# A change to a kernel

A Trainium2 kernel in raw Bass. Each change is traced through the code before it is run; then its result is given, and at the end why.

## The inputs

From the reference program:

~~~python
kernel_name = 'mk_hybrid_d1_jaxref_r8_3d8558'
~~~

The reference program's inputs, by name, type and shape:

~~~text
L0_attn_a_x: float32 [2, 2048, 128]
L0_attn_a_wq: float32 [1, 128, 128]
L0_attn_a_wk: float32 [1, 128, 128]
L0_attn_a_wv: float32 [1, 128, 128]
L0_attn_a_wo: float32 [1, 128, 128]
L0_attn_b_Wq: float32 [128, 1024]
L0_attn_b_Wk: float32 [128, 1024]
L0_attn_b_Wv: float32 [128, 1024]
L0_attn_b_Wf: float32 [128, 1024]
L0_attn_b_Wb: float32 [128, 16]
L0_attn_b_A_log: float32 [16]
L0_attn_b_dt_bias: float32 [1024]
L0_attn_b_Wg: float32 [128, 1024]
L0_attn_b_bg: float32 [1024]
L0_attn_b_Wo: float32 [1024, 128]
L0_attn_b_norm_w: float32 [64]
L0_ffn_W_r: float32 [128, 128]
L0_ffn_W_k: float32 [128, 128]
L0_ffn_W_v: float32 [128, 128]
L0_ffn_mu_r: float32 [128]
L0_ffn_mu_k: float32 [128]
~~~

## The kernel

This version passes the check below. Parts that the changes do not touch are left out, as marked.

~~~python
from contextlib import ExitStack
import numpy as np
import concourse.bass as bass
from concourse import mybir
F32 = mybir.dt.float32
F32R = mybir.dt.float32r
ALU = mybir.AluOpType
ACT = mybir.ActivationFunctionType
AX = mybir.AxisListType
P = 128
B, T, C = 2, 2048, 128
NT = T // P
GT = 4
G = GT * P
NG = T // G
H, D = 16, 64
HD = H * D
NP = H // 2
# ... lines 19 to 29 left out
def qkv_phase(nc, io, X, const, qk_hi, qk_lo, V):
    ctx = ExitStack()
    with ctx:
        sb = lambda name, shape, dt=F32: ctx.enter_context(nc.sbuf_tensor("qkv_" + name, shape, dt))
# ... lines 34 to 53 left out
        xt_ps = ctx.enter_context(nc.psum_tensor("qkv_xt_ps", [P, G], F32))
        pr_ps = [ctx.enter_context(nc.psum_tensor(f"qkv_pr_ps{k}", [P, G], F32)) for k in range(4)]
        v_ps = ctx.enter_context(nc.psum_tensor("qkv_v_ps", [P, G], F32))
# ... lines 57 to 84 left out
        def _(eng):
# ... lines 86 to 96 left out
            def rotated(i, b, r):
# ... lines 98 to 102 left out
                at = (r * B + b) * T + i * G
# ... lines 104 to 118 left out
        def _(eng):
# ... lines 120 to 128 left out
            def normalize(i, b):
                g = 2 * i + b
                eng.wait_ge(rstd_step, 2 * g + 2)
                for j in range(GT):
                    eng.tensor_scalar(xn[:, b, j * P:(j + 1) * P], X[:, bass.ds(tile_of(i, b, j), 1), :],
                                      mv[:, b, j, 0:1], rstd[:, b, j:j + 1], ALU.subtract, ALU.mult).then_inc(xn_ready, 1)
# ... lines 135 to 137 left out
            def products(i, b, r, first=False):
# ... lines 139 to 141 left out
                for k, (prod, table) in enumerate(((by_cos, cos), (by_sin, sin))):
                    eng.wait_ge(pr_full[2 * r + k], g + 1)
                    eng.tensor_tensor(prod[:, r, :], pr_ps[2 * r + k][:, :], table[:, bass.ds(i * G, G)],
                                      ALU.mult).then_inc(pr_read[2 * r + k], 1)
# ... lines 146 to 164 left out
        def _(eng):
            eng.wait_ge(loaded_w, 16)
            eng.activation(w_hi[:, :, :], w[:, 0:4, :], ACT.Copy).then_inc(w_hi_ready, 1)
            def copy_x(g, b):
                eng.wait_ge(xt_full, g + 1)
                eng.activation(xT[:, b, :], xt_ps[:, :], ACT.Copy).then_inc(xt_copied, 1)
                eng.activation(x_hi[:, b, :], xt_ps[:, :], ACT.Copy).then_inc(xt_copied, 1)
            def high_part(i, b, r):
                eng.wait_ge(rot_ready[r], 2 * i + b + 1)
                at = (r * B + b) * T + i * G
                eng.activation(qk_hi[:, bass.ds(at, G)], rot[:, r, :], ACT.Copy).then_inc(rot_hi[r], 1)
# ... lines 176 to 191 left out
        def _(eng):
            eng.wait_ge(loaded_const, 16)
            def turn_x(g, b, first=False):
                if not first:
                    eng.wait_ge(xt_copied, 2 * g)
                for j in range(GT):
                    eng.wait_ge(xn_ready, GT * g + j + 1)
                    mm = eng.transpose(xt_ps[:, j * P:(j + 1) * P], xn[:, b, j * P:(j + 1) * P], ident)
                mm.then_inc(xt_full, 1)
            def values(g, b, first=False):
# ... lines 202 to 204 left out
                for j in range(GT):
                    mm = eng.matmul(v_ps[:, j * P:(j + 1) * P], xT[:, b, j * P:(j + 1) * P], w[:, 4, :], start=True, stop=True)
                mm.then_inc(v_full, 1)
# ... lines 208 to 231 left out
def attention_phase(nc, io, X, const, qk_hi, qk_lo, V, w5_hi, w5_lo):
    ctx = ExitStack()
    with ctx:
        sb = lambda name, shape, dt=F32: ctx.enter_context(nc.sbuf_tensor("at_" + name, shape, dt))
# ... lines 236 to 250 left out
        s_ps = ctx.enter_context(nc.psum_tensor("at_s_ps", [P, T], F32))
        t_ps = [ctx.enter_context(nc.psum_tensor(f"at_t_ps{k}", [P, G], F32)) for k in range(2)]
        o_ps = [ctx.enter_context(nc.psum_tensor(f"at_o_ps{k}", [P, G], F32)) for k in range(2)]
# ... lines 254 to 270 left out
        BLK = [sum(blocks(m) for m in range(n)) for n in range(NT + 1)]
# ... lines 272 to 304 left out
        def _(eng):
            eng.dma_start(wo[:, :], io["wo"]).then_inc(wo_loaded, 16)
            for k in range(5):
                if k >= 2:
                    eng.wait_ge(w5_lo_done, k - 1)
                eng.dma_start(w5_raw[:, k % 2, :], io["w5"][:, k * HD:(k + 1) * HD]).then_inc(w5_loaded[k % 2], 16)
        @block.gpsimd
        def _(eng):
            def bring_q(b, n):
# ... lines 314 to 319 left out
                at = b * T + n * P
                eng.tensor_copy(q_hi[:, n % 2, :], qk_hi[:, bass.ds(at, P)]).then_inc(q_here, 1)
                eng.tensor_copy(q_lo[:, n % 2, :], qk_lo[:, bass.ds(at, P)]).then_inc(q_here, 1)
# ... lines 323 to 335 left out
        def _(eng):
            eng.wait_ge(wo_loaded, 16)
            eng.sem_inc(o_full, CREDIT)
            for j in range(NG):
                eng.sem_inc(s_full[j], CREDIT)
            def scores(b, n):
                N = b * NT + n
                eng.wait_ge(q_here, 2 * N + 2)
                for j in scored(n):
                    used = BLK[n - 1] + j + 1 if n >= 1 and j < blocks(n - 1) else 0
                    eng.wait_ge(exp_ready, b * BLK[NT] + used + CREDIT)
                    width = G if j < n // GT else max(2 * P, (n % GT + 1) * P)
                    at = (B + b) * T + j * G
                    out = s_ps[:, j * G:j * G + width]
                    k_hi, k_lo = qk_hi[:, bass.ds(at, width)], qk_lo[:, bass.ds(at, width)]
                    eng.matmul(out, q_hi[:, n % 2, :], k_hi, start=True, stop=False)
                    eng.matmul(out, q_lo[:, n % 2, :], k_hi, start=False, stop=False)
                    eng.matmul(out, q_hi[:, n % 2, :], k_lo, start=False, stop=True).then_inc(s_full[j], 1)
# ... lines 354 to 357 left out
            def transposes(b, n, j):
# ... lines 359 to 361 left out
                for t in range(min(GT, n + 1 - j * GT)):
                    mm = eng.transpose(bank[:, t * P:(t + 1) * P], probs[:, n % 2, (j * GT + t) * P:(j * GT + t + 1) * P], ident)
                mm.then_inc(full, 1)
            def values(b, n, j):
# ... lines 366 to 373 left out
                for t in range(min(GT, n + 1 - j * GT)):
                    kt = j * GT + t
                    mm = eng.matmul(o_ps[n % 2][:, 0:P], probsT[:, (BLK[n] + j) % 2, t * P:(t + 1) * P],
                                    V[:, bass.ds(b * NT + kt, 1), :], start=(kt == 0), stop=(kt == n))
                    if kt == n:
                        mm.then_inc(o_full, 1)
                    elif t == GT - 1:
                        mm.then_inc(pv_used, 1)
# ... lines 382 to 390 left out
            with eng.Fori(0, B) as b:
                scores(b, 0)
                for n in range(NT + 2):
                    last = blocks(n) if n < NT else 0
# ... lines 395 to 407 left out
        def _(eng):
            def maxima(b, n):
                N = b * NT + n
                last = n // GT
                for j in scored(n):
                    eng.wait_ge(s_full[j], b * BANK[j][NT] + BANK[j][n] + 1 + CREDIT)
                    if j == last:
                        diag = s_ps[:, n * P:(n + 1) * P]
                        eng.tensor_tensor(diag, diag, causal, ALU.add).then_inc(masked, 1)
                        eng.wait_ge(masked, N + 1)
                    end = min((j + 1) * G, (n + 1) * P)
                    eng.tensor_reduce(top[:, n % 2, j:j + 1], s_ps[:, j * G:end], AX.X, ALU.max).then_inc(top_ready, 1)
# ... lines 420 to 422 left out
                eng.tensor_scalar(ntop[:, n % 2, 1:2], ntop[:, n % 2, 0:1], 1.0 / C, None, ALU.mult).then_inc(ntop_step, 1)
            def sum_rows(b, n):
                N = b * NT + n
                eng.wait_ge(exp_ready, b * BLK[NT] + BLK[n + 1] + CREDIT)
                eng.tensor_reduce(total[:, n % 2, 0:1], psums[:, n % 2, 0:blocks(n)], AX.X, ALU.add).then_inc(total_step, 1)
# ... lines 428 to 433 left out
            def residual(b, n):
# ... lines 435 to 437 left out
                eng.tensor_tensor(xt, t_ps[k][:, 0:P].rearrange("p (t c) -> p t c", t=1), xt, ALU.add).then_inc(t_read[k], 1)
            for k in range(2):
                eng.sem_inc(t_read[k], CREDIT)
            with eng.Fori(0, B) as b:
                maxima(b, 0)
                for n in range(NT + 2):
                    last = blocks(n) if n < NT else 0
# ... lines 445 to 455 left out
        def _(eng):
            def exponentials(b, n):
# ... lines 458 to 464 left out
                for j in range(blocks(n)):
                    end = min((j + 1) * G, (n + 1) * P)
                    eng.activation(probs[:, n % 2, j * G:end], s_ps[:, j * G:end], ACT.Exp, bias=ntop[:, n % 2, 1:2],
                                   scale=1.0 / C, accum_out=psums[:, n % 2, j:j + 1]).then_inc(exp_ready, 1)
            def scale_o(b, n):
# ... lines 470 to 472 left out
                eng.activation(o_n[:, n % 2, :], o_ps[n % 2][:, 0:P], ACT.Copy, scale=total[:, n % 2, 1:2]).then_inc(o_ready, 1)
            eng.sem_inc(exp_ready, CREDIT)
            eng.sem_inc(o_ready, CREDIT)
# ... lines 476 to 483 left out
class Tile:
    def __init__(self, i, off):
        self.i, self.off = i, off
        self.m = 2 * i + off
        self.b = off % 2
        self.n = i + off // 2
        self.x = (off % 2) * NT + i + off // 2
    def later(self, k):
        return Tile(self.i, self.off + k)
    def count(self, per_tile, k=0):
        return 2 * per_tile * self.i + per_tile * self.off + k
def ffn_weights(nc, io, sb, sem):
# ... lines 496 to 505 left out
    with nc.Block() as block:
# ... lines 507 to 511 left out
        def _(eng):
            eng.wait_ge(loaded, 32)
            eng.tensor_scalar(rest[:, :], mu[:, :], -1.0, 1.0, ALU.mult, ALU.add).then_inc(rest_ready, 1)
            eng.tensor_scalar(wk[:, 0, :], w[:, 1, :], mu[:, 1:2], None, ALU.mult).then_inc(scaled, 1)
            eng.wait_ge(rest_ready, 1)
            eng.tensor_scalar(wk[:, 1, :], w[:, 1, :], rest[:, 1:2], None, ALU.mult).then_inc(scaled, 1)
            eng.tensor_scalar(wr[:, 0, :], w[:, 0, :], mu[:, 0:1], None, ALU.mult).then_inc(scaled, 1)
            eng.tensor_scalar(wr[:, 1, :], w[:, 0, :], rest[:, 0:1], None, ALU.mult).then_inc(scaled, 1)
            eng.tensor_scalar(wv[:, :], w[:, 2, :], 0.5, None, ALU.mult).then_inc(scaled, 1)
# ... lines 521 to 529 left out
def ffn_phase(nc, X, const, weights, name, out=None):
    wr, wk_hi, wk_lo, wv = weights
    ctx = ExitStack()
    with ctx:
        sb = lambda what, shape, dt=F32: ctx.enter_context(nc.sbuf_tensor(name + what, shape, dt))
        sem = lambda what: ctx.enter_context(nc.semaphore(name + what))
        psum = lambda what: ctx.enter_context(nc.psum_tensor(name + what, [P, G], F32))
# ... lines 537 to 554 left out
        o_ps = [psum(f"o_ps{b}") for b in range(2)]
# ... lines 556 to 570 left out
        def exists(g):
            return not isinstance(g.m, int) or 0 <= g.m < GROUPS
# ... lines 573 to 587 left out
        def _(eng):
# ... lines 589 to 592 left out
            def rstds(g):
                eng.wait_ge(moments_ready, g.count(1, 1))
                eng.tensor_tensor(rstd[:, g.b, :], mv[:, g.b, :, 1], eps[:, :], ALU.add).then_inc(rstd_step, 1)
# ... lines 596 to 608 left out
        def _(eng):
            eng.sem_inc(gated_ready, AHEAD)
            def moments(g):
                for j in range(GT):
                    mm = eng.bn_stats(stats[:, g.b, j, :], X[:, bass.ds(g.b * NT + g.n * GT + j, 1), :])
                mm.then_inc(stats_ready, 1)
                eng.wait_ge(stats_ready, g.count(1, 1))
                eng.memset(held[:, :], 0.0)
                for j in range(GT):
                    mm = eng.bn_aggr(mv[:, g.b, j, :], stats[:, g.b, j, :])
                mm.then_inc(moments_ready, 1)
            def normalize(g):
                eng.wait_ge(rstd_step, g.count(2, 2))
                if late(g):
                    eng.wait_ge(xt_full, g.count(1, -1))
                for j in range(GT):
                    eng.tensor_scalar(xn[:, g.b, j * P:(j + 1) * P], X[:, bass.ds(g.b * NT + g.n * GT + j, 1), :],
                                      mv[:, g.b, j, 0:1], rstd[:, g.b, j:j + 1], ALU.subtract, ALU.mult).then_inc(xn_ready, 1)
            def output(g):
                eng.wait_ge(r_ready, g.count(1, AHEAD + 1))
                eng.wait_ge(o_full, g.count(1, AHEAD + 1))
                eng.scalar_tensor_tensor(gated[:, g.b, :], r_tanh[:, g.b, :], 1.0, o_ps[g.b][:, :], ALU.add, ALU.mult).then_inc(gated_ready, 1)
                eng.wait_ge(gated_ready, g.count(1, AHEAD + 1))
                eng.tensor_tensor(tokens(g), gated[:, g.b, :].rearrange("p (t c) -> p t c", t=GT), tokens(g), ALU.add).then_inc(x_ready, 1)
# ... lines 633 to 639 left out
            moments(Tile(0, 0))
            run_slots(eng, slot)
        @block.scalar
        def _(eng):
            eng.sem_inc(r_ready, AHEAD)
            eng.sem_inc(k_pos_ready, AHEAD)
            eng.wait_ge(set_up, 3)
            def copy_x(g):
                eng.wait_ge(xt_full, g.count(1, 1))
                if late(g):
                    eng.wait_ge(k_full, g.count(1, -1))
                    eng.wait_ge(r_full, g.count(1, -1))
                    eng.activation(xT[:, g.b, 0:1], xT[:, g.b, G:G + 1], ACT.Copy).then_inc(carried, 1)
                    eng.wait_ge(carried, g.count(1, -1))
                eng.activation(xT[:, g.b, 1:1 + G], xt_ps[g.b][:, :], ACT.Copy).then_inc(xt_ready, 1)
                eng.wait_ge(xt_ready, g.count(1, 1))
                eng.activation(x_hi[:, g.b, :], xT[:, g.b, :], ACT.Copy).then_inc(hi_ready, 1)
# ... lines 657 to 666 left out
            def slot(g):
                if exists(g):
                    copy_x(g)
                if exists(g.later(-1)):
                    tanh(g.later(-1))
                    square(g.later(-1))
            run_slots(eng, slot)
        @block.tensor
        def _(eng):
            eng.sem_inc(o_full, AHEAD)
            def turn(g):
                if late(g):
                    eng.wait_ge(xt_ready, g.count(1, -1))
                for j in range(GT):
                    eng.wait_ge(xn_ready, g.count(GT, j + 1))
                    mm = eng.transpose(xt_ps[g.b][:, j * P:(j + 1) * P], xn[:, g.b, j * P:(j + 1) * P], ident)
                mm.then_inc(xt_full, 1)
            def keys(g):
                eng.wait_ge(lo_ready, g.count(1, 1))
                eng.wait_ge(k_pos_ready, g.count(1, AHEAD - 1))
                for shift in range(2):
# ... lines 688 to 690 left out
                    mm = eng.matmul(k_ps[g.b][:, :], wk_hi[:, shift, :], lo, start=False, stop=(shift == 1))
                mm.then_inc(k_full, 1)
            def receptance(g):
                eng.wait_ge(xt_ready, g.count(1, 1))
                eng.wait_ge(r_ready, g.count(1, AHEAD - 1))
                for j in range(GT):
                    ps = r_ps[g.b][:, j * P:(j + 1) * P]
                    eng.matmul(ps, xT[:, g.b, 1 + j * P:1 + (j + 1) * P], wr[:, 0, :], start=True, stop=False)
                    mm = eng.matmul(ps, xT[:, g.b, j * P:(j + 1) * P], wr[:, 1, :], start=False, stop=True)
                mm.then_inc(r_full, 1)
            def values(g):
                eng.wait_ge(k_act_ready, g.count(1, 1))
                eng.wait_ge(gated_ready, g.count(1, AHEAD - 1))
                for j in range(GT):
                    mm = eng.matmul(o_ps[g.b][:, j * P:(j + 1) * P], k_act[:, g.b, j * P:(j + 1) * P], wv[:, :], start=True, stop=True)
                mm.then_inc(o_full, 1)
            def slot(g):
                if exists(g):
                    turn(g)
                if exists(g.later(-1)):
                    receptance(g.later(-1))
                if exists(g.later(-2)):
                    values(g.later(-2))
                if exists(g.later(-1)):
                    keys(g.later(-1))
            run_slots(eng, slot)
PROJ = [("q", 0), ("f", 0), ("k", 0), ("f", 1), ("q", 1), ("g", 0), ("k", 1), ("g", 1), ("v", 0), ("v", 1)]
TURN = {job: k for k, job in enumerate(
    [("qT", 0), ("kT", 0), ("qT", 1), ("kT", 1), ("qk", 0), ("qk", 1), ("qk", 2), ("qk", 3), ("oT", 0), ("oT", 1)])}
NTURN = len(TURN)
def linear_phase(nc, io, X, const, w5_hi, w5_lo):
    ctx = ExitStack()
    with ctx:
        sb = lambda what, shape, dt=F32: ctx.enter_context(nc.sbuf_tensor("la_" + what, shape, dt))
        sem = lambda what: ctx.enter_context(nc.semaphore("la_" + what))
        psum = lambda what: ctx.enter_context(nc.psum_tensor("la_" + what, [P, G], F32))
        ident = const[:, C_IDENT:C_IDENT + P]
        w_beta = sb("w_beta", [P, H])
        w_out = sb("w_out", [P, NP, P])
        norm_w = sb("norm_w", [P, 1])
        bias_f = sb("bias_f", [P, HD])
        bias_g = sb("bias_g", [P, HD])
        rate = sb("rate", [P, H])
        rate_col = sb("rate_col", [P, NP])
        decay = sb("decay", [P, H, P])
        decay_q = sb("decay_q", [P, NP, P])
        decay_k = sb("decay_k", [P, H])
        decay_s = sb("decay_s", [P, NP])
        mhalf = sb("mhalf", [P, H])
        ones = sb("ones", [P, H])
# ... lines 741 to 747 stand in the diff
        xn = sb("xn", [P, 2, P])
        xT = sb("xT", [P, 2, P])
        x_hi = sb("x_hi", [P, 2, P], F32R)
        x_lo = sb("x_lo", [P, 2, P], F32R)
        f = sb("f", [P, 2, HD])
        gate = sb("gate", [P, 2, HD])
        q = sb("q", [P, 2, HD])
        k = sb("k", [P, 2, HD])
        v = sb("v", [P, 2, HD])
        sq_q = sb("sq_q", [P, HD])
        sq_k = sb("sq_k", [P, HD])
        sq_u = sb("sq_u", [P, HD])
        ssq = sb("ssq", [P, 2, H])
# ... lines 761 to 768 stand in the diff
        pT = sb("pT", [P, H, P])
        u = sb("u", [P, HD])
        ssu = sb("ssu", [P, H])
        scale = sb("scale", [P, 2, H])
        og = sb("og", [P, HD])
        oT = sb("oT", [P, NP, P])
        pr_ps = [psum(f"pr_ps{r}") for r in range(2)]
        t_ps = [psum(f"t_ps{r}") for r in range(2)]
        o_ps = [psum(f"o_ps{r}") for r in range(2)]
        m_ps = psum("m_ps")
        s_ps = psum("s_ps")
        loaded = sem("loaded")
        names = ("rate_step rate_ready set_up decay_exp decay_ready w_out_ready stats_ready moments_ready rstd_step xn_ready x_turned "
                 "xt_ready xlo_ready beta_full beta_ready fb_ready gb_ready f_ready g_ready "
                 "qsq_ready ksq_ready usq_ready qsq_summed ksq_summed ssq_ready ssk_ready ssu_ready coef_step vb_ready kd_ready faded_ready qd_ready "
                 "o_full u_ready state_full state_ready ug_ready scale_step og_ready y_full x_ready").split()
# ... lines 785 to 787 left out
        def by_head(ap):
            return ap.rearrange("p (h d) -> p h d", d=D)
        def over_d(ap):
            return ap.unsqueeze(2).broadcast_to([P, H, D])
# ... lines 792 to 794 left out
        def projected(eng, tl, kind, half):
            bank, before = proj(tl, (kind, half))
            eng.wait_ge(pr_read[bank], before + 1)
        def turn(tl, job):
            step = tl.later(1) if job[0] == "oT" else tl
            at = NTURN * step.off + TURN[job]
            absent = 2
            if isinstance(step.i, int) and step.m == 0 and TURN[job] < TURN["oT", 0]:
                absent = 0
            if isinstance(step.i, int) and step.m == B * NT:
                absent += TURN["oT", 0]
            return at % 2, NTURN * step.i + at // 2 - absent // 2
        with nc.Block() as block:
            @block.sync
            def _(eng):
                eng.dma_start(w_beta[:, :], io["wb"]).then_inc(loaded, 16)
                eng.dma_start(w_out[:, :, :], io["w_out"].rearrange("(r p) m -> p r m", p=P)).then_inc(loaded, 16)
                for half in range(2):
                    rows = slice(half * D, (half + 1) * D)
                    eng.dma_start(norm_w[rows, :], io["norm_w"].rearrange("(d o) -> d o", o=1)).then_inc(loaded, 16)
                    eng.dma_start(rate_col[rows, :], io["a_log_pairs"][half:half + 1, :].broadcast_to([D, NP])).then_inc(loaded, 16)
                for row, where, n_ in (("dt_bias", bias_f, HD), ("bg", bias_g, HD), ("a_log", rate, H)):
                    src = io[row].rearrange("(o n) -> o n", o=1).broadcast_to([P, n_])
                    eng.dma_start(where[:, :], src).then_inc(loaded, 16)
            @block.gpsimd
            def _(eng):
# ... lines 821 to 823 left out
                eng.memset(state[:, :, :, :], 0.0).then_inc(s["set_up"], 1)
            @block.vector
            def _(eng):
                eng.wait_ge(loaded, 16 * 9)
                eng.tensor_scalar(w_out[:, :, :], w_out[:, :, :], norm_w[:, 0:1], 4.0, ALU.mult, ALU.mult).then_inc(s["w_out_ready"], 1)
                eng.tensor_scalar(bias_f[:, :], bias_f[:, :], -1.0, None, ALU.mult).then_inc(s["w_out_ready"], 1)
                eng.wait_ge(s["rate_step"], 2)
                for r in (rate, rate_col):
                    eng.tensor_scalar(r[:, :], r[:, :], 1e30, -1.0, ALU.min, ALU.mult).then_inc(s["rate_ready"], 1)
                for h in range(H):
                    eng.wait_ge(s["decay_exp"], h + 1)
                    eng.tensor_tensor(decay[:, h, :], decay[:, h, :], const[:, C_STRICT:C_STRICT + P], ALU.mult).then_inc(s["decay_ready"], 1)
            @block.scalar
            def _(eng):
# ... lines 838 to 841 left out
                for h in range(H):
                    eng.activation(decay[:, h, :], const[:, C_LAG:C_LAG + P], ACT.Exp, scale=rate[:, h:h + 1]).then_inc(s["decay_exp"], 1)
                for r in range(NP):
                    eng.activation(decay_q[:, r, :], const[:, C_TPOS:C_TPOS + P], ACT.Exp, scale=rate_col[:, r:r + 1]).then_inc(s["decay_exp"], 1)
# ... lines 846 to 859 stand in the diff
            def turn_x(tl):
                if not isinstance(tl.m, int) or tl.m >= 3:
                    eng.wait_ge(s["x_ready"], tl.count(1, -2))
                elif tl.m == 2:
                    eng.wait_ge(s["beta_ready"], 1)
                elif tl.m == 1:
                    eng.wait_ge(s["xt_ready"], 2)
                eng.wait_ge(s["xn_ready"], tl.count(1, 1))
                eng.transpose(m_ps[:, 0:P], xn[:, tl.b, :], ident).then_inc(s["x_turned"], 1)
            def project(tl, job):
# ... lines 870 to 873 left out
                eng.wait_ge(pr_read[bank], before)
                col = PROJ.index(job) * G
                hi, lo = w5_hi[:, col:col + G], w5_lo[:, col:col + G]
# ... lines 877 to 884 stand in the diff
                eng.matmul(m_ps[:, 0:H], xT[:, tl.b, :], w_beta[:, :], start=True, stop=True).then_inc(s["beta_full"], 1)
            def turning(tl, job):
                bank, before = turn(tl, job)
# ... lines 888 to 892 left out
            def turn_qk(tl, job):
                kind, half = job
                projected(eng, tl, kind[0], half)
                ps, full = turning(tl, job)
                src = (q if kind == "qT" else k)[:, tl.b, :]
                for r in range(4):
                    pair = 4 * half + r
                    mm = eng.transpose(ps[:, r * P:(r + 1) * P], src[:, pair * P:(pair + 1) * P], ident)
                mm.then_inc(full, 1)
            def scores(tl, n_):
                banks = [turning(tl, ("qk", 2 * n_ + odd)) for odd in range(2)]
                for r in range(4):
                    for odd, (ps, full) in enumerate(banks):
                        rows, pair = slice(odd * D, (odd + 1) * D), 4 * n_ + r
# ... lines 907 to 927 stand in the diff
                    for pair in range(4 * half, 4 * half + 4):
                        at = (pair % 4) * P
                        eng.matmul(o_ps[half][:, at:at + P], qdT[:, pair, :], state[:, tl.b, pair, :], start=True, stop=False,
# ... lines 931 to 937 stand in the diff
                if half == 0:
                    eng.wait_ge(s["og_ready"], tl.count(1, 1))
                ps, full = turning(tl, ("oT", half))
                for r in range(4):
                    pair = 4 * half + r
                    mm = eng.transpose(ps[:, r * P:(r + 1) * P], og[:, pair * P:(pair + 1) * P], ident)
                mm.then_inc(full, 1)
            def project_out(tl):
                turned(tl, ("oT", 0))
                turned(tl, ("oT", 1))
                eng.wait_ge(s["x_ready"], tl.count(1, 1))
                eng.wait_ge(s["beta_ready"], min(tl.m + 3, LAST + 1) if isinstance(tl.m, int) else tl.count(1, 3))
# ... lines 950 to 977 stand in the diff
            project_out(Tile(0, LAST))
        @block.vector
        def _(eng):
            def layer_norm(tl):
                eng.bn_stats(stats[:, tl.b, :], X[:, bass.ds(tl.x, 1), :]).then_inc(s["stats_ready"], 1)
                eng.wait_ge(s["stats_ready"], tl.count(1, 1))
                eng.memset(held[:, :], 0.0)
                eng.bn_aggr(mv[:, tl.b, :], stats[:, tl.b, :]).then_inc(s["moments_ready"], 1)
            def normalize(tl):
                eng.wait_ge(s["rstd_step"], tl.count(2, 2))
                eng.tensor_scalar(xn[:, tl.b, :], X[:, bass.ds(tl.x, 1), :], mv[:, tl.b, 0:1], rstd[:, tl.b:tl.b + 1],
                                  ALU.subtract, ALU.mult).then_inc(s["xn_ready"], 1)
            def add_bias(tl, job):
                bank, before = proj(tl, job)
                eng.wait_ge(pr_full[bank], before + 1)
                kind, half = job
                where, bias, ready = (f, bias_f, s["fb_ready"]) if kind == "f" else (gate, bias_g, s["gb_ready"])
                part = slice(half * G, (half + 1) * G)
                if half == 0 and (not isinstance(tl.m, int) or tl.m >= 1):
                    if kind == "f":
                        eng.wait_ge(s["u_ready"], tl.count(2, -2))
                    else:
                        eng.wait_ge(s["ug_ready"], tl.count(1, -1))
                eng.tensor_tensor(where[:, tl.b, part], pr_ps[bank][:, :], bias[:, part], ALU.add).then_inc(pr_read[bank], 1)
            def decayed(tl, n_):
                bank, before = turn(tl, ("qk", n_))
                eng.wait_ge(t_full[bank], before + 1)
                if n_ == 0:
                    eng.wait_ge(s["o_full"], tl.count(2))
                heads = slice(8 * (n_ // 2) + n_ % 2, 8 * (n_ // 2) + 8, 2)
                eng.tensor_tensor(pT[:, heads, :], t_ps[bank][:, :].rearrange("p (h t) -> p h t", h=4),
                                  decay[:, heads, :], ALU.mult).then_inc(t_read[bank], 1)
            def gate_o(tl):
                for half in range(2):
                    part = slice(half * G, (half + 1) * G)
                    eng.wait_ge(s["o_full"], tl.count(2, half + 1))
                    eng.wait_ge(s["f_ready"], tl.count(1, 1))
                    eng.scalar_tensor_tensor(u[:, part], f[:, tl.b, part], 1.0, o_ps[half][:, :], ALU.add, ALU.mult).then_inc(s["u_ready"], 1)
            def new_state(tl):
                eng.wait_ge(s["state_full"], tl.count(1, 1))
                eng.wait_ge(s["faded_ready"], tl.count(1, 1))
                for half in range(2):
# ... lines 1020 to 1026 stand in the diff
            def guard(tl, where, summed, factor, ready):
                eng.wait_ge(s[summed], tl.count(1, 1))
                eng.tensor_scalar(where, where, L2_EPS ** 2, factor, ALU.max, ALU.mult).then_inc(s[ready], 1)
            def gate_u(tl):
                eng.wait_ge(s["g_ready"], tl.count(1, 1))
                eng.wait_ge(s["usq_ready"], tl.count(1, 1))
                eng.scalar_tensor_tensor(u[:, :], gate[:, tl.b, :], 1.0, u[:, :], ALU.add, ALU.mult).then_inc(s["ug_ready"], 1)
            def residual(tl):
# ... lines 1035 to 1087 stand in the diff
            residual(end)
        @block.scalar
        def _(eng):
            def copy_x(tl):
                eng.wait_ge(s["x_turned"], tl.count(1, 1))
                eng.activation(xT[:, tl.b, :], m_ps[:, 0:P], ACT.Copy).then_inc(s["xt_ready"], 1)
                eng.activation(x_hi[:, tl.b, :], m_ps[:, 0:P], ACT.Copy).then_inc(s["xt_ready"], 1)
            def silu(tl, job):
                bank, before = proj(tl, job)
                kind, half = job
                eng.wait_ge(pr_full[bank], before + 1)
                where = {"q": q, "k": k, "v": v}[kind]
                eng.activation(where[:, tl.b, half * G:(half + 1) * G], pr_ps[bank][:, :], ACT.Silu).then_inc(pr_read[bank], 1)
# ... lines 1101 to 1103 left out
            def copy_turned(tl, job, where):
                bank, before = turn(tl, job)
                half = job[1]
                eng.wait_ge(t_full[bank], before + 1)
                eng.activation(where[:, 4 * half:4 * half + 4, :], t_ps[bank][:, :].rearrange("p (r t) -> p r t", r=4),
# ... lines 1109 to 1112 left out
            def square_q(tl):
                projected(eng, tl, "q", 1)
                if not isinstance(tl.m, int) or tl.m >= 1:
                    eng.wait_ge(s["qsq_summed"], tl.count(1))
                eng.activation(sq_q[:, :], q[:, tl.b, :], ACT.Square).then_inc(s["qsq_ready"], 1)
            def square_k(tl):
                projected(eng, tl, "k", 1)
                if not isinstance(tl.m, int) or tl.m >= 1:
                    eng.wait_ge(s["ksq_summed"], tl.count(1))
                eng.activation(sq_k[:, :], k[:, tl.b, :], ACT.Square).then_inc(s["ksq_ready"], 1)
# ... lines 1123 to 1154 stand in the diff
            copy_x(start)
            copy_x(Tile(0, 1))
            for job in PROJ:
                if job[0] in "qkv":
                    silu(start, job)
# ... lines 1160 to 1167 stand in the diff
            copy_turned(end, ("oT", 0), oT)
            copy_turned(end, ("oT", 1), oT)
        @block.gpsimd
        def _(eng):
            def inverse_root(tl):
                eng.wait_ge(s["moments_ready"], tl.count(1, 1))
                eng.tensor_tensor(rstd[:, tl.b:tl.b + 1], mv[:, tl.b, 1:2], eps[:, :], ALU.add).then_inc(s["rstd_step"], 1)
                eng.wait_ge(s["rstd_step"], tl.count(2, 1))
                eng.tensor_tensor(rstd[:, tl.b:tl.b + 1], rstd[:, tl.b:tl.b + 1], mhalf[:, 0:1], ALU.pow).then_inc(s["rstd_step"], 1)
# ... lines 1177 to 1179 left out
            def coefficients(tl):
                b = tl.b
                eng.wait_ge(s["beta_ready"], tl.count(1, 1))
                eng.tensor_tensor(beta[:, b, :], beta[:, b, :], ones[:, :], ALU.add).then_inc(s["coef_step"], 1)
                eng.wait_ge(s["ssk_ready"], tl.count(1, 1))
# ... lines 1185 to 1202 stand in the diff
                eng.wait_ge(t_read[bank], before + 1)
                eng.tensor_tensor(qdT[:, :, :], qT[:, :, :], decay_q[:, :, :], ALU.mult).then_inc(s["qd_ready"], 1)
            def scale_u(tl):
                b = tl.b
                eng.wait_ge(s["ssu_ready"], tl.count(1, 1))
                eng.tensor_tensor(scale[:, b, :], ssq[:, b, :], ssu[:, :], ALU.add).then_inc(s["scale_step"], 1)
                eng.wait_ge(s["scale_step"], tl.count(2, 1))
                eng.tensor_tensor(scale[:, b, :], scale[:, b, :], mhalf[:, :], ALU.pow).then_inc(s["scale_step"], 1)
# ... lines 1211 to 1233 stand in the diff
    ctx = ExitStack()
    with ctx:
        sb = lambda name, shape, dt=F32: ctx.enter_context(nc.sbuf_tensor(name, shape, dt))
        X = sb("X", [P, B * NT, C])
        const = sb("const", [P, C_WIDTH])
        w5_hi = sb("w5_hi", [P, 5 * HD], F32R)
        w5_lo = sb("w5_lo", [P, 5 * HD], F32R)
# ... lines 1241 to 1250 left out
def constants():
# ... lines 1252 to 1260 left out
    half = C // 2
    freqs = np.power(np.float32(ROTARY_BASE), -np.arange(half, dtype=np.float32) / np.float32(half)).astype(np.float32)
# ... lines 1263 to 1265 left out
def kernel(**inputs):
# ... lines 1267 to 1274 left out
    arrays = {
# ... lines 1276 to 1283 left out
        "w5": np.concatenate([big[kind][:, half * G:(half + 1) * G] for kind, half in PROJ], axis=1),
# ... lines 1285 to 1288 left out
        "a_log_pairs": a["L0_attn_b_A_log"].reshape(NP, 2).T,
# ... lines 1290 to 1299 left out
~~~

## The check

Each version is built for the chip and then run in the instruction-level simulator with its race detector on. The run must end, and the outputs must be finite and agree with the reference within bounds. A version can fail by a data race, a semaphore race, a deadlock, NaN or inf, wrong values, a read of memory that it has not written, or a refusal by the build. The simulator fills memory that was never written with NaN and refuses most reads of bytes that still belong to an earlier tile. The race detector takes semaphore waits and drains, with what follows from them, as order. Queue order serves between TensorE's matmuls and transposes, except in the row-tile case below; on another engine it does not order a compute instruction's write after an earlier compute instruction's read, whatever the distance. It also counts as data races, when nothing orders them, two engines on one PSUM bank and 32-partition quadrant, reads included; two matmuls from different row tiles of one tiling mode into one bank and quadrant; and two Pool instructions in which different Q7 cores both read or both write the same 16 partitions, the cores being counted from each operand's start partition. A wait on an engine's compute instruction covers its earlier compute instructions. Most reads of SBUF or PSUM bytes last written under another tensor's name are refused, padding included.

## Change 1, to the kernel above

~~~diff
--- before.py
+++ after.py
@@ -741,7 +741,7 @@
         eps = sb("eps", [P, 1])
         held = sb("held", [P, 1])
         state = sb("state", [P, 2, NP, P])
-        faded = sb("faded", [P, 2, NP, P])
+        faded = sb("faded", [P, NP, P])
         stats = sb("stats", [P, 2, 6])
         mv = sb("mv", [P, 2, 2])
         rstd = sb("rstd", [P, 2])
@@ -761,8 +761,8 @@
         ssk = sb("ssk", [P, 2, H])
         beta = sb("beta", [P, 2, H])
         coef = sb("coef", [P, 2, H])
-        vb = sb("vb", [P, HD])
-        kd = sb("kd", [P, HD])
+        vb = sb("vb", [P, 2, HD])
+        kd = sb("kd", [P, 2, HD])
         qT = sb("qT", [P, NP, P])
         kT = sb("kT", [P, NP, P])
         qdT = sb("qdT", [P, NP, P])
@@ -846,14 +846,17 @@
                 eng.activation(decay_k[:, :], rate[:, :], ACT.Exp, scale=const[:, C_LEFT:C_LEFT + 1]).then_inc(s["decay_exp"], 1)
                 eng.activation(decay_s[:, :], rate_col[:, :], ACT.Exp, scale=float(P)).then_inc(s["decay_exp"], 1)
         LAST = B * NT - 1
+        STATE_START = 2
+        def exists(tl):
+            return not isinstance(tl.m, int) or 0 <= tl.m <= LAST
         def run_steps(eng, step):
-            step(Tile(0, 0), first=True)
-            loops = (LAST - 2) // 2
+            step(Tile(0, 0))
+            loops = (LAST - 3) // 2
             with eng.Fori(0, loops) as i:
                 step(Tile(i, 1))
                 step(Tile(i, 2))
             for m in range(2 * loops + 1, LAST + 1):
-                step(Tile(0, m), ahead=m + 2 <= LAST, last=m == LAST)
+                step(Tile(0, m))
         block = ctx.enter_context(nc.Block())
         @block.tensor
         def _(eng):
@@ -877,8 +880,8 @@
                 eng.matmul(pr_ps[bank][:, :], x_hi[:, tl.b, :], hi, start=True, stop=False)
                 eng.matmul(pr_ps[bank][:, :], x_hi[:, tl.b, :], lo, start=False, stop=False)
                 eng.matmul(pr_ps[bank][:, :], x_lo[:, tl.b, :], hi, start=False, stop=True).then_inc(pr_full[bank], 1)
-            def betas(tl, ahead):
-                if ahead:
+            def betas(tl):
+                if exists(tl.later(1)):
                     eng.wait_ge(s["xt_ready"], tl.count(2, 4))
                 else:
                     eng.wait_ge(s["x_ready"], tl.count(1, -1))
@@ -907,21 +910,20 @@
                         mm = eng.matmul(ps[:, r * P:(r + 1) * P], kT[rows, pair, :], qT[rows, pair, :], start=True, stop=True)
                         if r == 3:
                             mm.then_inc(full, 1)
-            def update(tl, first):
+            def update(tl):
                 eng.wait_ge(s["kd_ready"], tl.count(1, 1))
                 eng.wait_ge(s["vb_ready"], tl.count(1, 1))
-                if not first:
-                    eng.wait_ge(s["state_ready"], tl.count(2))
+                eng.wait_ge(s["state_ready"], tl.count(2, STATE_START))
                 for h in range(H):
                     rows, cols = slice((h % 2) * D, (h % 2 + 1) * D), slice(h * D, (h + 1) * D)
-                    mm = eng.matmul(s_ps[rows, (h // 2) * D:(h // 2 + 1) * D], kd[:, cols], vb[:, cols], start=True, stop=True)
+                    mm = eng.matmul(s_ps[rows, (h // 2) * D:(h // 2 + 1) * D], kd[:, tl.b, cols], vb[:, tl.b, cols], start=True, stop=True)
                 mm.then_inc(s["state_full"], 1)
-            def attend(tl, first):
+            def attend(tl):
                 eng.wait_ge(s["qd_ready"], tl.count(1, 1))
-                if not first:
-                    eng.wait_ge(s["state_ready"], tl.count(2))
+                eng.wait_ge(s["vb_ready"], tl.count(1, 1))
+                eng.wait_ge(s["state_ready"], tl.count(2, STATE_START - 2))
                 for half in range(2):
-                    if not first:
+                    if exists(tl.later(-1)):
                         eng.wait_ge(s["u_ready"], tl.count(2, half - 1))
                     turned(tl, ("qk", 2 * half))
                     turned(tl, ("qk", 2 * half + 1))
@@ -931,7 +933,7 @@
                                    skip_group_check=True)
                         for h in (2 * pair, 2 * pair + 1):
                             at = (h % 8) * D
-                            mm = eng.matmul(o_ps[half][:, at:at + D], pT[:, h, :], vb[:, h * D:(h + 1) * D], start=False, stop=True,
+                            mm = eng.matmul(o_ps[half][:, at:at + D], pT[:, h, :], vb[:, tl.b, h * D:(h + 1) * D], start=False, stop=True,
                                             skip_group_check=True)
                     mm.then_inc(s["o_full"], 1)
             def turn_o(tl, half):
@@ -950,28 +952,28 @@
                 for pair in range(NP):
                     mm = eng.matmul(m_ps[:, 0:P], oT[:, pair, :], w_out[:, pair, :], start=(pair == 0), stop=(pair == NP - 1))
                 mm.then_inc(s["y_full"], 1)
-            def step(tl, first=False, ahead=True, last=False):
+            def step(tl):
                 nxt, prv = tl.later(1), tl.later(-1)
                 own = [lambda j=j: turn_qk(tl, j) for j in (("qT", 0), ("kT", 0), ("qT", 1), ("kT", 1))]
-                own += [lambda: scores(tl, 0), lambda: turn_x(tl.later(2)) if ahead else None, lambda: scores(tl, 1),
-                        lambda: None if last else betas(nxt, ahead)]
+                own += [lambda: turn_x(tl.later(2)) if exists(tl.later(2)) else None, lambda: scores(tl, 0), lambda: None,
+                        lambda: scores(tl, 1), lambda: betas(nxt) if exists(nxt) else None]
                 for n_, job in enumerate(PROJ):
-                    if not last:
+                    if exists(nxt):
                         project(nxt, job)
                     if n_ < len(own):
                         own[n_]()
-                if not first:
+                if exists(prv):
                     turn_o(prv, 0)
                     turn_o(prv, 1)
-                attend(tl, first)
-                if not first:
+                attend(tl)
+                if exists(prv):
                     project_out(prv)
-                update(tl, first)
+                update(tl)
             turn_x(Tile(0, 0))
             turn_x(Tile(0, 1))
             for job in PROJ:
                 project(Tile(0, 0), job)
-            betas(Tile(0, 0), True)
+            betas(Tile(0, 0))
             run_steps(eng, step)
             turn_o(Tile(0, LAST), 0)
             turn_o(Tile(0, LAST), 1)
@@ -1020,7 +1022,7 @@
                     rows = slice(half * D, (half + 1) * D)
                     ps = s_ps[rows, :].rearrange("p (r e) -> p r e", r=NP)
                     cols = slice(half * D, (half + 1) * D)
-                    eng.tensor_tensor(state[rows, tl.b, :, cols], ps, faded[rows, tl.b, :, cols], ALU.add).then_inc(s["state_ready"], 1)
+                    eng.tensor_tensor(state[rows, tl.b, :, cols], ps, faded[rows, :, cols], ALU.add).then_inc(s["state_ready"], 1)
             def sum_squares(tl, where, sq, ready, done):
                 eng.wait_ge(s[ready], tl.count(1, 1))
                 eng.tensor_reduce(where, by_head(sq[:, :]), AX.X, ALU.add).then_inc(s[done], 1)
@@ -1035,53 +1037,54 @@
                 eng.wait_ge(s["y_full"], tl.count(1, 1))
                 xs = X[:, bass.ds(tl.x, 1), :]
                 eng.tensor_tensor(xs, m_ps[:, 0:P].rearrange("p (t c) -> p t c", t=1), xs, ALU.add).then_inc(s["x_ready"], 1)
-            def step(tl, first=False, ahead=True, last=False):
+            def step(tl):
                 nxt, prv = tl.later(1), tl.later(-1)
-                if not first:
-                    gate_o(prv)
-                if ahead:
-                    layer_norm(tl.later(2))
-                if not last:
+                if exists(nxt):
                     add_bias(nxt, ("f", 0))
-                if not first:
+                if exists(prv):
                     new_state(prv)
-                if not last:
+                if exists(nxt):
                     add_bias(nxt, ("f", 1))
-                if not first:
+                if exists(tl.later(2)):
+                    normalize(tl.later(2))
+                if exists(prv):
                     sum_squares(prv, ssu[:, :], sq_u, "usq_ready", "ssu_ready")
-                    gate_u(prv)
-                if ahead:
-                    normalize(tl.later(2))
                 decayed(tl, 0)
                 decayed(tl, 1)
-                if not last:
+                if exists(nxt):
                     add_bias(nxt, ("g", 0))
-                    if not first:
+                if exists(prv):
+                    gate_u(prv)
+                decayed(tl, 2)
+                if exists(nxt):
+                    add_bias(nxt, ("g", 1))
+                decayed(tl, 3)
+                if exists(nxt):
+                    sum_squares(nxt, ssk[:, nxt.b, :], sq_k, "ksq_ready", "ksq_summed")
+                    guard(nxt, ssk[:, nxt.b, :], "ksq_summed", 4.0, "ssk_ready")
+                    if exists(prv):
                         eng.wait_ge(s["scale_step"], nxt.count(2, -3))
                     sum_squares(nxt, ssq[:, nxt.b, :], sq_q, "qsq_ready", "qsq_summed")
-                decayed(tl, 2)
-                if not last:
                     guard(nxt, ssq[:, nxt.b, :], "qsq_summed", 256 * RMS_EPS, "ssq_ready")
-                decayed(tl, 3)
-                if not last:
-                    add_bias(nxt, ("g", 1))
-                    sum_squares(nxt, ssk[:, nxt.b, :], sq_k, "ksq_ready", "ksq_summed")
-                    guard(nxt, ssk[:, nxt.b, :], "ksq_summed", 4.0, "ssk_ready")
-                if not first:
+                if exists(tl.later(3)):
+                    layer_norm(tl.later(3))
+                gate_o(tl)
+                if exists(prv):
                     residual(prv)
             eng.sem_inc(s["x_ready"], 1)
-            for m in range(2):
+            eng.sem_inc(s["state_ready"], STATE_START)
+            for m in range(3):
                 layer_norm(Tile(0, m))
-                normalize(Tile(0, m))
+                if m < 2:
+                    normalize(Tile(0, m))
             for job in (("f", 0), ("f", 1), ("g", 0), ("g", 1)):
                 add_bias(Tile(0, 0), job)
+            sum_squares(Tile(0, 0), ssk[:, 0, :], sq_k, "ksq_ready", "ksq_summed")
+            guard(Tile(0, 0), ssk[:, 0, :], "ksq_summed", 4.0, "ssk_ready")
             sum_squares(Tile(0, 0), ssq[:, 0, :], sq_q, "qsq_ready", "qsq_summed")
             guard(Tile(0, 0), ssq[:, 0, :], "qsq_summed", 256 * RMS_EPS, "ssq_ready")
-            sum_squares(Tile(0, 0), ssk[:, 0, :], sq_k, "ksq_ready", "ksq_summed")
-            guard(Tile(0, 0), ssk[:, 0, :], "ksq_summed", 4.0, "ssk_ready")
             run_steps(eng, step)
             end = Tile(0, LAST)
-            gate_o(end)
             new_state(end)
             sum_squares(end, ssu[:, :], sq_u, "usq_ready", "ssu_ready")
             gate_u(end)
@@ -1123,32 +1126,32 @@
             def square_u(tl):
                 eng.wait_ge(s["u_ready"], tl.count(2, 2))
                 eng.activation(sq_u[:, :], u[:, :], ACT.Square).then_inc(s["usq_ready"], 1)
-            def step(tl, first=False, ahead=True, last=False):
+            def step(tl):
                 nxt, prv = tl.later(1), tl.later(-1)
-                if not last:
+                if exists(nxt):
                     silu(nxt, ("q", 0))
                 copy_turned(tl, ("qT", 0), qT)
                 copy_turned(tl, ("kT", 0), kT)
-                if not first:
-                    square_u(prv)
-                if not last:
+                if exists(nxt):
                     silu(nxt, ("k", 0))
                 copy_turned(tl, ("qT", 1), qT)
                 copy_turned(tl, ("kT", 1), kT)
-                if not last:
+                if exists(prv):
+                    square_u(prv)
+                if exists(nxt):
                     silu(nxt, ("q", 1))
-                    square_q(nxt)
+                if exists(tl.later(2)):
+                    copy_x(tl.later(2))
+                if exists(nxt):
                     tanh(nxt, f, "f", "f_ready")
-                if ahead:
-                    copy_x(tl.later(2))
-                if not last:
                     silu(nxt, ("k", 1))
                     square_k(nxt)
+                    square_q(nxt)
                     beta_tanh(nxt)
                     silu(nxt, ("v", 0))
                     tanh(nxt, gate, "g", "g_ready")
                     silu(nxt, ("v", 1))
-                if not first:
+                if exists(prv):
                     copy_turned(prv, ("oT", 0), oT)
                     copy_turned(prv, ("oT", 1), oT)
             start = Tile(0, 0)
@@ -1160,8 +1163,8 @@
             tanh(start, f, "f", "f_ready")
             tanh(start, gate, "g", "g_ready")
             beta_tanh(start)
+            square_k(start)
             square_q(start)
-            square_k(start)
             run_steps(eng, step)
             end = Tile(0, LAST)
             square_u(end)
@@ -1185,18 +1188,17 @@
                 eng.tensor_tensor(coef[:, b, :], ssk[:, b, :], mhalf[:, :], ALU.pow).then_inc(s["coef_step"], 1)
                 eng.wait_ge(s["coef_step"], tl.count(3, 2))
                 eng.tensor_tensor(coef[:, b, :], coef[:, b, :], beta[:, b, :], ALU.mult).then_inc(s["coef_step"], 1)
-            def weigh(tl, first):
+            def weigh(tl):
                 eng.wait_ge(s["coef_step"], tl.count(3, 3))
                 projected(eng, tl, "v", 0)
                 projected(eng, tl, "v", 1)
-                if not first:
-                    eng.wait_ge(s["state_full"], tl.count(1))
-                eng.tensor_tensor(by_head(vb[:, :]), by_head(v[:, tl.b, :]), over_d(coef[:, tl.b, :]), ALU.mult).then_inc(s["vb_ready"], 1)
-                eng.tensor_tensor(by_head(kd[:, :]), by_head(k[:, tl.b, :]), over_d(decay_k[:, :]), ALU.mult).then_inc(s["kd_ready"], 1)
-            def fade(tl, first):
-                if not first:
-                    eng.wait_ge(s["state_ready"], tl.count(2))
-                eng.tensor_tensor(faded[:, tl.b, :, :], state[:, tl.b, :, :], decay_s[:, :].unsqueeze(2).broadcast_to([P, NP, P]),
+                if exists(tl.later(-2)):
+                    eng.wait_ge(s["state_full"], tl.count(1, -1))
+                eng.tensor_tensor(by_head(vb[:, tl.b, :]), by_head(v[:, tl.b, :]), over_d(coef[:, tl.b, :]), ALU.mult).then_inc(s["vb_ready"], 1)
+                eng.tensor_tensor(by_head(kd[:, tl.b, :]), by_head(k[:, tl.b, :]), over_d(decay_k[:, :]), ALU.mult).then_inc(s["kd_ready"], 1)
+            def fade(tl):
+                eng.wait_ge(s["state_ready"], tl.count(2, STATE_START))
+                eng.tensor_tensor(faded[:, :, :], state[:, tl.b, :, :], decay_s[:, :].unsqueeze(2).broadcast_to([P, NP, P]),
                                   ALU.mult).then_inc(s["faded_ready"], 1)
             def decay_queries(tl):
                 bank, before = turn(tl, ("qT", 1))
@@ -1211,23 +1213,26 @@
                 eng.wait_ge(s["scale_step"], tl.count(2, 2))
                 eng.wait_ge(s["ug_ready"], tl.count(1, 1))
                 eng.tensor_tensor(by_head(og[:, :]), by_head(u[:, :]), over_d(scale[:, b, :]), ALU.mult).then_inc(s["og_ready"], 1)
-            def step(tl, first=False, ahead=True, last=False):
+            def step(tl):
                 nxt, prv = tl.later(1), tl.later(-1)
-                if ahead:
-                    inverse_root(tl.later(2))
-                weigh(tl, first)
-                if not first:
+                if exists(prv):
                     scale_u(prv)
                 decay_queries(tl)
-                if ahead:
+                fade(tl)
+                if exists(tl.later(2)):
                     low_x(tl.later(2))
-                fade(tl, first)
-                if not last:
+                if exists(nxt):
                     coefficients(nxt)
+                if exists(tl.later(3)):
+                    inverse_root(tl.later(3))
+                if exists(nxt):
+                    weigh(nxt)
             for m in range(2):
                 inverse_root(Tile(0, m))
                 low_x(Tile(0, m))
+            inverse_root(Tile(0, 2))
             coefficients(Tile(0, 0))
+            weigh(Tile(0, 0))
             run_steps(eng, step)
             scale_u(Tile(0, LAST))
 def build(nc, io, out):
~~~

### Trace

1. The diff, hunk by hunk.
 - Buffers: `faded` drops to one slot, [P, NP, P]; `vb` and `kd` get two slots, [P, 2, HD].
 - `run_steps`: `STATE_START = 2`, `exists`, `loops = (LAST - 3) // 2`; the `first/ahead/last` flags go.
 - Tensor: `betas` asks `exists`; `update` and `attend` wait on `state_ready` with the credit; `attend` also waits on `vb_ready`; `turn_x` moves ahead of `scores(tl, 0)`.
 - Vector: the step is reordered (`gate_o(tl)` to the end, `layer_norm` three ahead, `gate_u(prv)` after the bias of g half 0); `state_ready` gets a credit of 2; three `layer_norm` calls in the prologue.
 - Scalar: `square_u`, `copy_x`, `square_q` move; `square_k` precedes `square_q`.
 - Pool: `weigh` runs one tile ahead, `inverse_root` three ahead, `fade` follows `decay_queries`.

2. Loop bounds. B*NT = 32, LAST = 31, loops = 28 // 2 = 14. Step 0 runs alone, the loop covers m = 1 to 28, and the tail runs 29, 30, 31. In the loop the highest `later(3)` is 28 + 3 = 31 and the lowest `later(-1)` is 0, so `exists` returning True for a register m is right. `weigh(nxt)` in the loop starts at nxt = 2, whose `later(-2)` is tile 0.

3. `vb` and `kd`: can `weigh(t+1)` overwrite a slot still in use? Its slot was last read by `attend(t-1)` and `update(t-1)`. It waits `state_full` >= `count(1, -1)` of t+1, which is t, and `update(t-1)` brings `state_full` to t. TensorE matmuls complete in program order, so this covers the earlier `attend` too.

4. `state_ready`. It starts at 2 and `new_state(m)` adds 2, ending at 2m+4. `attend(t)` waits for 2t, which is `new_state(t-2)`, the previous tile of that batch. `update(t)` and `fade(t)` wait for 2t+2, which is `new_state(t-1)`. So the one-slot `faded` is rewritten only after `new_state(t-1)` has read it. `update(0)` and `fade(0)` need 2 and get it from `eng.sem_inc(s["state_ready"], STATE_START)`. The single slot is covered.

5. Layer norm three ahead. In the prologue `layer_norm(Tile(0, 2))` writes `mv[:, 0, :]`, which `normalize(Tile(0, 0))` read on the same engine. `wait_ge(s["stats_ready"], 3)` waits for a later Vector instruction, hence covers `normalize(0)` before `bn_aggr`. `inverse_root(2)` waits `moments_ready` 3, covering the read of `rstd`. In step t the same lines serve for t+3 against t+1.

6. `silu(nxt, ("k", 0))` now comes before `square_u(prv)`. Does it overwrite k while `weigh(t-1)` reads it? Its `pr_full` comes from a tensor projection in step t, behind `update(t-1)`, which waited `kd_ready` for t-1. That read is finished.

7. Now the Vector step, starting with step 0 (nxt = 1, prv absent). `add_bias(1, ("f", 0))` waits `u_ready` >= `count(2, -2)` = 0. `add_bias(1, ("g", 0))` waits `ug_ready` >= `count(1, -1)` = 0. `gate_u` is skipped. `gate_o(0)` at the end raises `u_ready` to 2. `attend(0)` gets `vb_ready` 1 from the prologue's `weigh(Tile(0, 0))`. Nothing in these lines stops step 0.

8. Vector step 1: the loop's first trip, `Tile(i, 1)` with i = 0, nxt = `Tile(i, 2)`, prv = `Tile(i, 0)`. `add_bias(nxt, ("f", 0))` waits `u_ready` >= 2*2 - 2 = 2, met by `gate_o(0)`. `new_state(0)` waits `state_full` 1 and `faded_ready` 1, from `update(0)` and `fade(0)`. `sum_squares(prv, ...)` waits `usq_ready` 1, from `square_u(0)` in scalar step 1.

9. Next in step 1: `decayed(tl, 0)`, `decayed(tl, 1)`, then `add_bias(nxt, ("g", 0))`. Its guard is `half == 0 and (not isinstance(tl.m, int) or tl.m >= 1)`, true here, and it takes the branch `eng.wait_ge(s["ug_ready"], tl.count(1, -1))`. With i = 0, off = 2 the value is 0 + 2 - 1 = 1. Who brings `ug_ready` to 1? The printed increment is in `gate_u`: `...ALU.add, ALU.mult).then_inc(s["ug_ready"], 1)`.

10. Where is `gate_u(0)`? After the diff the order is `add_bias(nxt, ("g", 0))`, then `if exists(prv): gate_u(prv)`. It stands on the same Vector queue, behind the wait that needs it. Before the change `gate_u(prv)` came ahead of `normalize(tl.later(2))` and of both g biases, so the wait was already met.

11. Could a credit close it? The prologue's `sem_inc` calls raise `x_ready` and `state_ready` only. `scale_u` waits on `ug_ready` and does not raise it. The wait is no stray count: tile 2 reuses `gate[:, 0, :]`, which `gate_u(0)` reads, and `gate_u(0)` leaves `ug_ready` at exactly 1. So 1 is demanded while the value is 0, and the only printed increment is behind the wait.

12. Spread of the stall. Pool's `scale_u(0)` in step 1 waits `scale_step` and then `ug_ready` 1, so it halts before `og`. Tensor's `turn_o(0, 0)` needs `og_ready`, and the g bank is not read, so its later projections into that bank halt too. Scalar halts at the g tanh for tile 2 or earlier. No engine can raise `ug_ready`.

13. Remaining places, briefly. `gate_o(t)` rewriting `u` waits `o_full` of `attend(t)`, which follows `turn_o(prv)` and hence `og_ready`. `ssq` is guarded by `scale_step` >= 2t-1. `m_ps`: `turn_x(t+2)` waits `x_ready` >= t, from `residual(t-2)`; `betas(t+1)` waits `xt_ready` 2t+6, which is `copy_x(t+2)`. These add no earlier failure.

14. Weighing. The buffer and credit changes count out right, and no race was found up to step 1. The Vector engine's wait for `ug_ready` 1 in front of its own `gate_u(0)` is certain on every schedule, in the first loop trip. The forecast is a deadlock.

Verdict before the run: it deadlocks (chance of passing: 3 in 100).

### Result

The version deadlocked.

~~~text
DeadlockException: Deadlock detected!
simulate(): machine quiescent with 14 timeline(s) still parked — deadlock:
  Core 0: DVE waits for an instruction of its own.
  The program has branches, so an instruction said to be still to come may never run.
  Core 0: DVE is stuck at I-5358 (TensorTensor, kernel.py:1003): la_ug_ready (Sem213) is 0 and must be >= 1. DVE I-5361 (TensorScalarPtr, kernel.py:1035) would add 1, but comes 2 instructions after this wait, on the same engine; 5 more instructions would add to it.
  Core 0: PL is stuck at I-6005 (TensorTensor, kernel.py:1215): la_ug_ready (Sem213) is 0 and must be >= 1. DVE I-5361 (TensorScalarPtr, kernel.py:1035) would add 1, but comes 2 instructions after I-5358, where DVE is stuck; 5 more instructions would add to it.
  Core 0: ACT
~~~

## Trying a fix

Step 10 holds: DVE's I-5358 needs `la_ug_ready` 1, while `gate_u`'s I-5361 follows two instructions later; PL's I-6005 waits for the same increment. The ACT line is cut. `gate_u(prv)` must precede the half-0 g bias; swapping those neighbours keeps the rest of the new order.

~~~diff
--- before.py
+++ after.py
@@ -1052,8 +1052,8 @@
                 decayed(tl, 0)
                 decayed(tl, 1)
+                if exists(prv):
+                    gate_u(prv)
                 if exists(nxt):
                     add_bias(nxt, ("g", 0))
-                if exists(prv):
-                    gate_u(prv)
                 decayed(tl, 2)
                 if exists(nxt):
~~~

After the swap, `gate_u(prv)` needs `usq_ready`, already awaited by `sum_squares(prv, ...)`, and `g_ready` from the previous step. It raises `ug_ready` to the count that the g bias demands, so `gate[:, nxt.b, :]` is still protected. No count or buffer changes. The remaining risk is a fault in later loop trips or the left-out lines; counting the other waits through the loop and tail found none. A pass is likely. Chance of passing: 88 in 100.

The patched version passed the check.

The pass confirms that `gate_u(prv)` ahead of the half-0 g bias lets the waits be met through the loop and tail; the patched version was not run on a chip. It cures the fault, since the wait stays and guards `gate`. Given up is only the new place of `gate_u` behind that bias. Directly behind `sum_squares(prv, ...)`, its place before the change, it would also stand ahead of the bias (not run). The try named the wrong step for `g_ready`: in step t, `gate_u(prv)` needs the g tanh of Scalar step t-2, or that of the prologue for tile 0, not that of step t-1.

## Why change 1 failed

The deciding rule comes from the code: one in-order engine queue cannot meet a wait with an increment that stands behind it. The PSUM page of the Trainium skill also states that the VectorE queue is strict FIFO.

A chip would hang too: the unmet wait is in the program itself (not run).

The trace in hindsight. The forecast of a deadlock was right. Steps 9 and 10 decided it, and they hold.

Step 11's doubt is settled by the first result: no credit raised `ug_ready`. Step 12 rested partly on left-out lines, since `proj`, which sets the projection banks, is not printed. Its Pool claim is confirmed; the cut message lists ACT without saying where it stands, and the Tensor stall stays unconfirmed.

The first run could not test what steps 3 to 6 and 13 say of later tiles, which lie beyond the stall. The patched version keeps those buffers, counts and waits, and ran to the end with no race reported, which agrees with these steps.

To carry over. When calls are reordered on one engine, list each call's wait and the call that increments that semaphore; if both are on that engine, check with real tile numbers that enough increments still come first. If the increment is on another engine, follow the waits ahead of it as well, since a circle of waits across engines stalls in the same way.
